# A change to a kernel

A Trainium2 kernel in Tile for eight cores. Each change is traced through the code before it is run; then its result is given, and at the end why.

## The inputs

From the reference program:

~~~python
kernel_name = 'mk_adj_resnorm_d4_adj_r2_5aefa1'
~~~

The reference program's inputs, by name, type and shape, before any split over the cores:

~~~text
x: bfloat16 [64, 128, 256]
adj: bfloat16 [64, 128, 128]
L0_gnn_W1: bfloat16 [512, 256]
L0_gnn_b1: bfloat16 [512]
L0_gnn_gamma: bfloat16 [512]
L0_gnn_beta: bfloat16 [512]
L0_gnn_W2: bfloat16 [256, 512]
L0_gnn_b2: bfloat16 [256]
L1_gnn_W_qk: bfloat16 [128, 256]
L1_gnn_W_v: bfloat16 [256, 256]
L2_gnn_Wv: bfloat16 [256, 256]
L2_gnn_bv: bfloat16 [256]
L2_gnn_aw: bfloat16 [512, 1]
L2_gnn_ab: bfloat16 [1]
L2_gnn_Wk: bfloat16 [3, 256, 256]
L2_gnn_bk: bfloat16 [3, 256]
L3_gnn_w: bfloat16 [256, 256]
L3_gnn_a: bfloat16 [256]
~~~

## The kernel

This version passes the check below.

~~~python
import concourse.bass as bass
import concourse.tile as tile
from concourse import mybir
from concourse.libnrt import (
    PhysicalAddress,
    get_dma_mask_from_physical,
    logical_to_physical_core_id,
)
from concourse.masks import make_identity
from concourse.replica_groups import CoreAddress
BF = mybir.dt.bfloat16
F16 = mybir.dt.float16
F32 = mybir.dt.float32
ALU = mybir.AluOpType
ACT = mybir.ActivationFunctionType
AX = mybir.AxisListType
EIGHT = ("core_a", "core_b", "hbm")
NG = 8
PAIRS = 4
D = 256
EPS = 1e-5
def input_shard_spec():
    return {"x": (EIGHT, None, None), "adj": (EIGHT, None, None)}
def _route_to_rank0(arm):
    node = arm.pa.node_id
    base = arm.logical - arm.logical % 8
    me = arm.pa.phys
    peer = logical_to_physical_core_id(base, node)
    addr = CoreAddress.from_physical(peer)
    return addr.pnc, addr.rid, get_dma_mask_from_physical(me, peer)
def kernel(tc, ins, outs):
    nc = tc.nc
    out = outs[0]
    V, S, G, T = nc.vector, nc.scalar, nc.gpsimd, nc.tensor
    import contextlib
    with contextlib.ExitStack() as st:
        cpool = st.enter_context(tc.sbuf_pool(name="const", bufs=1))
        gpool = st.enter_context(tc.sbuf_pool(name="graphs", bufs=1))
        wk = st.enter_context(tc.sbuf_pool(name="work", bufs=4))
        sm = st.enter_context(tc.sbuf_pool(name="small", bufs=8))
        ps = st.enter_context(tc.psum_pool(name="ps", bufs=8))
        def bank(shape, dt=F32):
            return ps.tile(shape, dt, tag="ps", name="ps")
        adj = gpool.tile([128, NG, 128], BF, name="adj")
        x = gpool.tile([128, NG, D], BF, name="x")
        adj_d = ins["adj"][:, :, :].rearrange("g c e -> c g e")
        x_d = ins["x"][:, :, :].rearrange("g c d -> c g d")
        w1 = cpool.tile([128, 4, 256], BF, name="w1")
        w2 = cpool.tile([128, 2, 512], BF, name="w2")
        gcol = cpool.tile([128, 4], BF, name="gcol")
        bcol = cpool.tile([128, 4], BF, name="bcol")
        b1c = cpool.tile([128, 4], BF, name="b1c")
        b2bc = cpool.tile([128, 256], BF, name="b2bc")
        wqk = cpool.tile([128, 256], BF, name="wqk")
        wv1 = cpool.tile([128, 2, 256], BF, name="wv1")
        wv2 = cpool.tile([128, 2, 256], BF, name="wv2")
        bvc = cpool.tile([128, 2], BF, name="bvc")
        awc = cpool.tile([128, 4], BF, name="awc")
        ab = cpool.tile([128, 1], BF, name="ab")
        wkk = cpool.tile([128, 3, 2, 256], BF, name="wkk")
        bk = cpool.tile([128, 256], BF, name="bk")
        w3 = cpool.tile([128, 2, 256], BF, name="w3")
        a3c = cpool.tile([128, 2], BF, name="a3c")
        def col(name, n):
            ap = ins[name][:] if len(ins[name].shape) == 1 else ins[name][:, :].rearrange("a b -> (a b)")
            return ap.rearrange("(k p) -> p k", p=128)
        def row(name, n):
            return ins[name][:].rearrange("(o n) -> o n", o=1).broadcast_to((128, n))
        for q in range(PAIRS):
            (nc.sync, nc.scalar)[q % 2].dma_start(out=adj[:, 2 * q:2 * q + 2, :], in_=adj_d[:, 2 * q:2 * q + 2, :])
            if q == 1:
                nc.sync.dma_start(out=x[:, 0:2, :], in_=x_d[:, 0:2, :])
                nc.scalar.dma_start(out=w1[:], in_=ins["L0_gnn_W1"][:, :].rearrange("(k p) d -> p k d", p=128))
        nc.sync.dma_start(out=w2[:], in_=ins["L0_gnn_W2"][:, :].rearrange("(k p) h -> p k h", p=128))
        nc.sync.dma_start(out=b1c[:], in_=col("L0_gnn_b1", 512))
        nc.sync.dma_start(out=gcol[:], in_=col("L0_gnn_gamma", 512))
        nc.sync.dma_start(out=bcol[:], in_=col("L0_gnn_beta", 512))
        nc.sync.dma_start(out=b2bc[:], in_=row("L0_gnn_b2", 256))
        nc.sync.dma_start(out=x[:, 2:4, :], in_=x_d[:, 2:4, :])
        nc.sync.dma_start(out=wqk[:], in_=ins["L1_gnn_W_qk"][:, :])
        nc.sync.dma_start(out=wv1[:], in_=ins["L1_gnn_W_v"][:, :].rearrange("(k p) d -> p k d", p=128))
        nc.sync.dma_start(out=x[:, 4:8, :], in_=x_d[:, 4:8, :])
        nc.sync.dma_start(out=wv2[:], in_=ins["L2_gnn_Wv"][:, :].rearrange("(k p) d -> p k d", p=128))
        nc.sync.dma_start(out=awc[:], in_=col("L2_gnn_aw", 512))
        nc.sync.dma_start(out=bvc[:], in_=col("L2_gnn_bv", 256))
        nc.sync.dma_start(out=ab[:], in_=row("L2_gnn_ab", 1))
        nc.sync.dma_start(out=w3[:], in_=ins["L3_gnn_w"][:, :].rearrange("(k p) o -> p k o", p=128))
        nc.sync.dma_start(out=a3c[:], in_=col("L3_gnn_a", 256))
        nc.sync.dma_start(out=wkk[:], in_=ins["L2_gnn_Wk"][:, :, :].rearrange("l (k p) o -> p l k o", p=128))
        V.memset(bk[:], 0.0)
        nc.sync.dma_start(out=bk[0:3, :], in_=ins["L2_gnn_bk"][:, :])
        psp = nc.sync.partition_id()
        idb = cpool.tile([128, 128], BF, name="idb")
        idh = cpool.tile([128, 128], F16, name="idh")
        idf = cpool.tile([128, 128], F32, name="idf")
        id2 = cpool.tile([128, 128], F16, name="id2")
        ones = cpool.tile([128, 128], BF, name="ones")
        onesf = cpool.tile([128, 128], F32, name="onesf")
        mhalf = cpool.tile([128, 8], F32, name="mhalf")
        make_identity(nc, idf[:])
        V.tensor_copy(idb[:], idf[:])
        V.tensor_copy(idh[:], idf[:])
        V.tensor_scalar(id2[:], idf[:], 2.0, None, op0=ALU.mult)
        V.memset(ones[:], 1.0)
        V.memset(onesf[:], 1.0)
        V.memset(mhalf[:], -0.5)
        def flat(t):
            return t.rearrange("p a b -> p (a b)")
        def scopy(o, i):
            S.copy(o, i)
        def spread(c):
            return c.broadcast_to((128, 128))
        vcopy = V.tensor_copy
        adjT = gpool.tile([128, NG, 128], BF, name="adjT")
        hT = gpool.tile([128, NG, 128], BF, name="hT")
        hN = gpool.tile([128, NG, 128], BF, name="hN")
        pT = gpool.tile([128, NG, 128], BF, name="pT")
        ra = gpool.tile([128, NG], F32, name="ra")
        def adjacency(q):
            gs = slice(2 * q, 2 * q + 2)
            pa = bank([128, 2, 128], BF)
            for i in range(2):
                T.transpose(pa[:, i, :], adj[:, 2 * q + i, :], idb[:])
            V.tensor_scalar(hN[:, gs, :], adj[:, gs, :], 0.0, None, op0=ALU.not_equal)
            V.tensor_scalar(hT[:, gs, :], pa[:], 0.0, None, op0=ALU.not_equal)
            scopy(adjT[:, gs, :], pa[:])
            yield
            pd = bank([128, 512])
            pdv = pd[:, 256:262].rearrange("p (a b) -> p a b", a=3)
            for i in range(2):
                g = 2 * q + i
                T.matmul(pd[:, 256 + i:257 + i], lhsT=hN[:, g, :], rhs=ones[:, 0:1], start=True, stop=True)
                T.matmul(pd[:, 258 + i:259 + i], lhsT=hT[:, g, :], rhs=adjT[:, g, 0:1], start=True, stop=True)
                T.matmul(pd[:, 260 + i:261 + i], lhsT=adjT[:, g, :], rhs=ones[:, 0:1], start=True, stop=True)
            yield
            gt = sm.tile([128, 2, 2], F32, name="gt")
            sf = sm.tile([128, 2, 2], F32, name="sf")
            bd = sm.tile([128, 2, 2], F32, name="bd")
            V.tensor_scalar(sf[:], pdv[:, 0:2, :], 1e-37, None, op0=ALU.max)
            V.tensor_scalar(gt[:], pdv[:, 0:2, :], 0.0, None, op0=ALU.is_gt)
            V.reciprocal(sf[:], sf[:])
            V.tensor_tensor(bd[:], sf[:], gt[:], op=ALU.mult)
            scopy(ra[:, gs], pdv[:, 2, :])
            yield
            for i in range(2):
                T.matmul(pd[:, 128 * i:128 * i + 128], lhsT=spread(bd[:, 1, i:i + 1]), rhs=idf[:], start=True, stop=True)
            hb = wk.tile([128, 2, 128], BF, name="hb", bufs=2)
            for i in range(2):
                V.scalar_tensor_tensor(hb[:, i, :], hT[:, 2 * q + i, :], bd[:, 0, i:i + 1], pd[:, 128 * i:128 * i + 128],
                                       op0=ALU.mult, op1=ALU.mult)
            yield
            for i in range(2):
                T.matmul(pd[:, 256 + 128 * i:384 + 128 * i], lhsT=hT[:, 2 * q + i, :], rhs=hb[:, i, :], start=True, stop=True)
            scopy(flat(pT[:, gs, :]), pd[:, 256:512])
            yield
        def transpose_into(dst, blocks, ident, dt, copy):
            p = bank([128, len(blocks), 128], dt)
            for i, b in enumerate(blocks):
                T.transpose(p[:, i, :], b, ident[:])
            copy(dst, flat(p[:]))
        w1T = cpool.tile([128, 2, 512], BF, name="w1T")
        w2T = cpool.tile([128, 4, 257], F16, name="w2T")
        w2r = cpool.tile([128, 4, 256], BF, name="w2r")
        w2g = cpool.tile([128, 4, 256], F16, name="w2g")
        wb = cpool.tile([128, 256], F16, name="wb")
        b1f = cpool.tile([128, 4], F32, name="b1f")
        wqkv = cpool.tile([128, 2, 384], BF, name="wqkv")
        ub = cpool.tile([128, 3, 2, 128], F16, name="ub")
        cb = cpool.tile([128, 2], F32, name="cb")
        w3c = cpool.tile([128, 2, 256], F16, name="w3c")
        xb = gpool.tile([128, NG, D], F16, name="xb")
        def weights1():
            vcopy(b1f[:], b1c[:])
            G.tensor_scalar(b2h[:], b2bc[:], 0.5, 0.0, op0=ALU.mult, op1=ALU.add)
            for k in range(2):
                transpose_into(w1T[:, k, :], [w1[:, h, k * 128:(k + 1) * 128] for h in range(4)], idb, BF,
                               (scopy, vcopy)[k])
            yield
        def weights2():
            G.tensor_copy(bvb[:], bcol[:].unsqueeze(2).to_broadcast((128, 4, 128)))
            for j in range(2):
                transpose_into(flat(w2r[:, 2 * j:2 * j + 2, :]),
                               [w2[:, k, h * 128:(h + 1) * 128] for h in (2 * j, 2 * j + 1) for k in range(2)],
                               idb, BF, scopy)
            gf = cpool.tile([128, 4], F32, name="gf")
            vcopy(gf[:], gcol[:])
            yield
            pm = bank([128, 2, 256])
            for h in range(4):
                V.tensor_scalar(w2g[:, h, :], w2r[:, h, :], gf[:, h:h + 1], None, op0=ALU.mult)
                T.matmul(pm[:, 0, :], lhsT=onh[:], rhs=w2g[:, h, :], start=h == 0, stop=h == 3)
            for h in range(4):
                T.matmul(pm[:, 1, :], lhsT=bvb[:, h, :], rhs=w2r[:, h, :], start=h == 0, stop=h == 3)
            yield
            for h in range(4):
                V.tensor_tensor(w2T[:, h, 0:256], w2g[:, h, :], pm[:, 0, :], op=ALU.subtract)
            scopy(wb[:], pm[:, 1, :])
            yield
        onh = cpool.tile([128, 128], F16, name="onh")
        V.memset(onh[:], 1.0 / 512)
        V.memset(w2T[:, :, 256:257], 1.0)
        b2h = cpool.tile([128, 256], BF, name="b2h")
        bvb = cpool.tile([128, 4, 128], BF, name="bvb")
        def weights3():
            sv = sm.tile([128, 2], F32, name="sv")
            wvr = cpool.tile([128, 2, 256], F32, name="wvr")
            for k in range(2):
                p = bank([128, 3, 128], BF)
                for j, b in enumerate([wqk[:, k * 128:(k + 1) * 128]] + [wv1[:, o, k * 128:(k + 1) * 128] for o in range(2)]):
                    T.transpose(p[:, j, :], b, idb[:])
                scopy(wqkv[:, k, 0:128], p[:, 0, :])
                S.activation(wvr[:, k, :], flat(p[:, 1:3, :]), ACT.Copy, accum_out=sv[:, k:k + 1])
            yield
            V.tensor_scalar(sv[:], sv[:], 1.0 / 256, None, op0=ALU.mult)
            for k in range(2):
                V.tensor_scalar(wqkv[:, k, 128:384], wvr[:, k, :], sv[:, k:k + 1], None, op0=ALU.subtract)
            yield
        def weights4():
            vT = cpool.tile([128, 2, 2, 256], BF, name="vT")
            for j, m in enumerate((wv2, w3)):
                transpose_into(vT[:, j, :, :].rearrange("p a b -> p (a b)"),
                               [m[:, k, o * 128:(o + 1) * 128] for o in range(2) for k in range(2)], idb, BF, scopy)
            yield
            for j in range(3):
                pu = bank([128, 2, 128])
                for k in range(2):
                    for o in range(2):
                        v = (awc[:, o:o + 1], awc[:, 2 + o:3 + o], a3c[:, o:o + 1])[j]
                        T.matmul(pu[:, k, :], lhsT=vT[:, j // 2, o, k * 128:(k + 1) * 128],
                                 rhs=spread(v), start=o == 0, stop=o == 1)
                scopy(ub[:, j, :, :], pu[:])
            pc = bank([128, 1])
            n = 0
            for o in range(2):
                for j in range(2):
                    T.matmul(pc[:], lhsT=spread(bvc[:, o:o + 1]), rhs=awc[:, 2 * j + o:2 * j + o + 1],
                             start=n == 0, stop=n == 3)
                    n += 1
            V.tensor_tensor(cb[:, 0:1], pc[:], ab[:], op=ALU.add)
            V.tensor_scalar(cb[:, 1:2], cb[:, 0:1], 0.2, None, op0=ALU.mult)
            yield
            s3 = sm.tile([128, 2], F32, name="s3")
            V.reduce_sum(s3[:], w3[:], axis=AX.X)
            V.tensor_scalar(s3[:], s3[:], 1.0 / 256, None, op0=ALU.mult)
            for k in range(2):
                V.tensor_scalar(w3c[:, k, :], w3[:, k, :], s3[:, k:k + 1], None, op0=ALU.subtract)
            yield
        fin = gpool.tile([128, NG, D], BF, name="fin")
        def power(v):
            r = sm.tile([128, 2], F32, name="rstd")
            G.tensor_tensor(r[:], v, mhalf[:, 0:2], op=ALU.pow)
            return r
        def mean_square(z):
            sq = wk.tile([128, 2, 256], BF, name="sq", bufs=2)
            ss = sm.tile([128, 2], F32, name="ss")
            for i in range(2):
                S.activation(sq[:, i, :], z[:, i, :], ACT.Square, scale=0.0625, accum_out=ss[:, i:i + 1])
            return ss
        def transposed(src, name):
            p = bank([128, 2, 2, 128], F16)
            for k in range(2):
                for i in range(2):
                    T.transpose(p[:, k, i, :], src[:, i, k * 128:(k + 1) * 128], idh[:])
            t = wk.tile([128, 2, 2, 128], F16, name=name)
            scopy(t[:].rearrange("p a b c -> p (a b c)"), p[:].rearrange("p a b c -> p (a b c)"))
            return t
        def layers(pr_):
            g0 = 2 * pr_
            gs = slice(g0, g0 + 2)
            p = bank([128, 2, 2, 128])
            for k in range(2):
                for i in range(2):
                    T.matmul(p[:, k, i, :], lhsT=x[:, g0 + i, k * 128:(k + 1) * 128], rhs=pT[:, g0 + i, :],
                             start=True, stop=True)
            pxT = wk.tile([128, 2, 256], BF, name="pxT")
            scopy(flat(pxT[:]), p[:].rearrange("p a b c -> p (a b c)"))
            for i in range(2):
                G.tensor_tensor(xb[:, g0 + i, :], x[:, g0 + i, :], b2h[:], op=ALU.add)
            yield
            rT = wk.tile([128, 4, 256], F16, name="rT", bufs=2)
            rq = wk.tile([128, 4, 256], BF, name="rq", bufs=2)
            for hh in range(2):
                p = bank([128, 2, 256])
                for j in range(2):
                    h = 2 * hh + j
                    for k in range(2):
                        T.matmul(p[:, j, :], lhsT=w1T[:, k, h * 128:(h + 1) * 128], rhs=pxT[:, k, :],
                                 start=k == 0, stop=k == 1)
                S.activation(rT[:, 2 * hh, :], p[:, 0, :], ACT.Relu, bias=b1f[:, 2 * hh:2 * hh + 1])
                V.tensor_scalar(rT[:, 2 * hh + 1, :], p[:, 1, :], b1f[:, 2 * hh + 1:2 * hh + 2], 0.0, op0=ALU.add, op1=ALU.max)
                V.tensor_tensor(rq[:, 2 * hh:2 * hh + 2, :], rT[:, 2 * hh:2 * hh + 2, :], rT[:, 2 * hh:2 * hh + 2, :], op=ALU.mult)
                yield
            rw = [bank([128, 512]) for i in range(2)]
            st_ = sm.tile([128, 2, 2], F32, name="st")
            for i in range(2):
                for h in range(4):
                    T.matmul(rw[i][:, 0:257], lhsT=rT[:, h, i * 128:(i + 1) * 128], rhs=w2T[:, h, :], start=h == 0, stop=h == 3)
                for h in range(4):
                    T.matmul(rw[i][:, 257:258], lhsT=rq[:, h, i * 128:(i + 1) * 128], rhs=ones[:, 0:1], start=h == 0, stop=h == 3)
                V.tensor_scalar(st_[:, :, i], rw[i][:, 256:258], 1.0 / 512, None, op0=ALU.mult)
            yield
            vr = sm.tile([128, 2], F32, name="vr")
            V.scalar_tensor_tensor(vr[:], st_[:, 0, :], -1.0, st_[:, 0, :], op0=ALU.mult, op1=ALU.mult)
            V.scalar_tensor_tensor(vr[:], st_[:, 1, :], EPS, vr[:], op0=ALU.add, op1=ALU.add)
            rs = power(vr[:])
            yield
            t = wk.tile([128, 2, 256], F16, name="t")
            for i in range(2):
                V.scalar_tensor_tensor(t[:, i, :], rw[i][:, 0:256], rs[:, i:i + 1], wb[:], op0=ALU.mult, op1=ALU.add)
            yield
            zp = bank([128, 2, 256])
            for i in range(2):
                T.matmul(zp[:, i, :], lhsT=id2[:], rhs=xb[:, g0 + i, :], start=True, stop=False)
                T.matmul(zp[:, i, :], lhsT=pT[:, g0 + i, :], rhs=t[:, i, :], start=False, stop=True)
            z = wk.tile([128, 2, 256], F16, name="z")
            scopy(z[:], zp[:])
            yield
            bs = sm.tile([128, 2, 6], F32, name="bs")
            mv = sm.tile([128, 2, 2], F32, name="mv")
            for i in range(2):
                V.bn_stats(bs[:, i, :], z[:, i, :])
            for i in range(2):
                V.bn_aggr(mv[:, i, :], bs[:, i, :])
            vr = sm.tile([128, 2], F32, name="vr")
            V.tensor_scalar(vr[:], mv[:, :, 1], EPS, None, op0=ALU.add)
            r = power(vr[:])
            yield
            x1 = wk.tile([128, 2, 256], F16, name="x1")
            for i in range(2):
                V.tensor_scalar(x1[:, i, :], z[:, i, :], mv[:, i, 0:1], r[:, i:i + 1], op0=ALU.subtract, op1=ALU.mult)
            yield
            xT = transposed(x1, "x1T")
            yield
            qk = wk.tile([128, 2, 128], F16, name="qk")
            b = bank([128, 512])
            for i in range(2):
                for k in range(2):
                    T.matmul(b[:, i * 128:(i + 1) * 128], lhsT=xT[:, k, i, :], rhs=wqkv[:, k, 0:128],
                             start=k == 0, stop=k == 1)
            scopy(flat(qk[:]), b[:, 0:256])
            yield
            for i in range(2):
                T.matmul(b[:, 256 + 64 * i:320 + 64 * i], lhsT=adjT[:, g0 + i, :], rhs=qk[:, i, 64:128],
                         start=True, stop=True)
            qa = wk.tile([128, 2, 64], F32, name="qa", bufs=2)
            ww = sm.tile([128, 2], F32, name="ww")
            for i in range(2):
                V.scalar_tensor_tensor(qa[:, i, :], b[:, 256 + 64 * i:320 + 64 * i], 1.0, qk[:, i, 0:64],
                                       op0=ALU.mult, op1=ALU.mult, accum_out=ww[:, i:i + 1])
            yield
            for i in range(2):
                T.matmul(b[:, 128 * i:128 * i + 128], lhsT=spread(ww[:, i:i + 1]), rhs=idf[:], start=True, stop=True)
            vp = bank([128, 2, 256])
            for i in range(2):
                for k in range(2):
                    T.matmul(vp[:, i, :], lhsT=xT[:, k, i, :], rhs=wqkv[:, k, 128:384], start=k == 0, stop=k == 1)
            mx = sm.tile([128, 2], F32, name="mx")
            V.reduce_max(mx[:], b[:, 0:256].rearrange("p (a b) -> p a b", a=2), axis=AX.X)
            wm = sm.tile([128, 2], F32, name="wm")
            V.tensor_tensor(wm[:], ww[:], mx[:], op=ALU.subtract)
            ee = sm.tile([128, 2], F32, name="ee")
            S.activation(ee[:], wm[:], ACT.Exp, scale=0.125)
            yield
            T.matmul(b[:, 384:386], lhsT=onesf[:], rhs=ee[:], start=True, stop=True)
            rr = sm.tile([128, 2], F32, name="rr")
            V.reciprocal(rr[:], b[:, 384:386])
            V.tensor_tensor(rr[:], ee[:], rr[:], op=ALU.mult)
            yield
            z = wk.tile([128, 2, 256], F16, name="z")
            for i in range(2):
                V.scalar_tensor_tensor(z[:, i, :], vp[:, i, :], rr[:, i:i + 1], x1[:, i, :],
                                       op0=ALU.mult, op1=ALU.add)
            ss = mean_square(z)
            yield
            vr = sm.tile([128, 2], F32, name="vr")
            V.tensor_scalar(vr[:], ss[:], EPS, None, op0=ALU.add)
            r = power(vr[:])
            yield
            x2 = wk.tile([128, 2, 256], F16, name="x2")
            for i in range(2):
                V.tensor_scalar(x2[:, i, :], z[:, i, :], r[:, i:i + 1], None, op0=ALU.mult)
            yield
            xT = transposed(x2, "x2T")
            yield
            b = bank([128, 512])
            for k in range(2):
                T.matmul(b[:, 0:256], lhsT=ub[:, 1, k, :], rhs=flat(xT[:, k, :, :]), start=k == 0, stop=False)
            for i in range(2):
                for k in range(2):
                    T.matmul(b[:, 128 * i:128 * i + 128], lhsT=xT[:, k, i, :], rhs=ub[:, 0, k, :], start=False, stop=i + k == 2)
            e1 = wk.tile([128, 2, 128], BF, name="e1")
            e2 = wk.tile([128, 2, 128], BF, name="e2")
            S.activation(flat(e1[:]), b[:, 0:256], ACT.Exp, bias=cb[:, 0:1])
            S.activation(flat(e2[:]), b[:, 0:256], ACT.Exp, bias=cb[:, 1:2], scale=0.2)
            y2 = wk.tile([128, 2, 256], F16, name="y2")
            yp = bank([128, 2, 256])
            for i in range(2):
                for k in range(2):
                    T.matmul(yp[:, i, :], lhsT=xT[:, k, i, :], rhs=wkk[:, 2, k, :], start=k == 0, stop=k == 1)
            yield
            V.tensor_tensor(e1[:], e1[:], e2[:], op=ALU.max)
            al = wk.tile([128, 2, 128], BF, name="al")
            V.tensor_tensor(al[:], e1[:], adjT[:, gs, :], op=ALU.mult)
            scopy(y2[:], yp[:])
            yield
            for i in range(2):
                T.matmul(b[:, i:1 + i], lhsT=al[:, i, :], rhs=ones[:, 0:1], start=True, stop=True)
            ri = sm.tile([128, 2], F32, name="ri")
            rib = sm.tile([128, 2], BF, name="rib")
            V.tensor_scalar(ri[:], b[:, 0:2], 1e-12, None, op0=ALU.add)
            with nc.allow_low_precision(reason="row scale of a bf16 matrix"):
                V.reciprocal(rib[:], ri[:])
            yield
            for i in range(2):
                T.matmul(b[:, 256 + 128 * i:384 + 128 * i], lhsT=spread(rib[:, i:i + 1]), rhs=idb[:], start=True, stop=True)
            tr = wk.tile([128, 2, 128], BF, name="tr")
            V.tensor_tensor(tr[:], b[:, 256:512].rearrange("p (a b) -> p a b", a=2), al[:], op=ALU.mult)
            yield
            y1 = wk.tile([128, 2, 256], F16, name="y1")
            yp = bank([128, 2, 256])
            for i in range(2):
                for k in range(2):
                    T.matmul(yp[:, i, :], lhsT=xT[:, k, i, :], rhs=wkk[:, 1, k, :], start=k == 0, stop=False)
                T.matmul(yp[:, i, :], lhsT=tr[:, i, :], rhs=y2[:, i, :], start=False, stop=True)
            scopy(y1[:], yp[:])
            yield
            yp = bank([128, 2, 256])
            for i in range(2):
                T.matmul(yp[:, i, :], lhsT=ones[:], rhs=bk[:], start=True, stop=False)
                for k in range(2):
                    T.matmul(yp[:, i, :], lhsT=xT[:, k, i, :], rhs=wkk[:, 0, k, :], start=False, stop=False)
                T.matmul(yp[:, i, :], lhsT=tr[:, i, :], rhs=y1[:, i, :], start=False, stop=True)
            z = wk.tile([128, 2, 256], F16, name="z")
            zs = sm.tile([128, 2], F32, name="zs")
            for i in range(2):
                V.scalar_tensor_tensor(z[:, i, :], yp[:, i, :], 0.0, x2[:, i, :], op0=ALU.max, op1=ALU.add,
                                       accum_out=zs[:, i:i + 1])
            ss = mean_square(z)
            yield
            vr = sm.tile([128, 2], F32, name="vr")
            zm = sm.tile([128, 2], F32, name="zm")
            V.tensor_scalar(zm[:], zs[:], 1.0 / 256, None, op0=ALU.mult)
            V.scalar_tensor_tensor(vr[:], zm[:], -1.0, zm[:], op0=ALU.mult, op1=ALU.mult)
            V.scalar_tensor_tensor(vr[:], vr[:], EPS, ss[:], op0=ALU.add, op1=ALU.add)
            r = power(vr[:])
            yield
            x3 = wk.tile([128, 2, 256], F16, name="x3")
            for i in range(2):
                V.tensor_scalar(x3[:, i, :], z[:, i, :], zm[:, i:i + 1], r[:, i:i + 1], op0=ALU.subtract, op1=ALU.mult)
            yield
            xT = transposed(x3, "x3T")
            yield
            b = bank([128, 512])
            for k in range(2):
                T.matmul(b[:, 0:256], lhsT=ub[:, 2, k, :], rhs=flat(xT[:, k, :, :]), start=k == 0, stop=False)
            for i in range(2):
                for k in range(2):
                    T.matmul(b[:, 128 * i:128 * i + 128], lhsT=xT[:, k, i, :], rhs=ub[:, 2, k, :], start=False, stop=i + k == 2)
            th = wk.tile([128, 2, 128], F32, name="th")
            S.activation(flat(th[:]), b[:, 0:256], ACT.Tanh, scale=0.125)
            e1 = wk.tile([128, 2, 128], BF, name="e1")
            e2 = wk.tile([128, 2, 128], BF, name="e2")
            S.activation(e1[:], th[:], ACT.Exp, scale=8.0)
            S.activation(e2[:], th[:], ACT.Exp, scale=0.8)
            xw = wk.tile([128, 2, 256], F16, name="xw")
            yp = bank([128, 2, 256])
            for i in range(2):
                for k in range(2):
                    T.matmul(yp[:, i, :], lhsT=xT[:, k, i, :], rhs=w3c[:, k, :], start=k == 0, stop=k == 1)
            yield
            V.tensor_tensor(e1[:], e1[:], e2[:], op=ALU.max)
            al = wk.tile([128, 2, 128], BF, name="al")
            V.tensor_tensor(al[:], e1[:], adjT[:, gs, :], op=ALU.mult)
            scopy(xw[:], yp[:])
            yield
            z = wk.tile([128, 2, 256], F16, name="z")
            up = bank([128, 2, 256])
            for i in range(2):
                T.matmul(b[:, i:i + 1], lhsT=al[:, i, :], rhs=ones[:, 0:1], start=True, stop=True)
            for i in range(2):
                T.matmul(up[:, i, :], lhsT=al[:, i, :], rhs=xw[:, i, :], start=True, stop=True)
            rt = sm.tile([128, 2], F32, name="rt")
            V.reciprocal(rt[:], b[:, 0:2])
            V.tensor_tensor(rt[:], rt[:], ra[:, gs], op=ALU.mult)
            yield
            for i in range(2):
                V.scalar_tensor_tensor(z[:, i, :], up[:, i, :], rt[:, i:i + 1], x3[:, i, :], op0=ALU.mult, op1=ALU.add)
            ss = mean_square(z)
            yield
            vr = sm.tile([128, 2], F32, name="vr")
            V.tensor_scalar(vr[:], ss[:], EPS, None, op0=ALU.add)
            r = power(vr[:])
            yield
            for i in range(2):
                V.tensor_scalar(fin[:, g0 + i, :], z[:, i, :], r[:, i:i + 1], None, op0=ALU.mult)
            yield
            send(pr_)
            yield
            yield
            yield
            store(pr_)
        gat = gpool.tile([128, 8, NG, D], BF, name="gat")
        out_v = out[:, :, :].rearrange("(r g) c d -> c r g d", r=8)
        cc = st.enter_context(tc.collective(replica_groups=[list(range(8))], sems=PAIRS, shared_outs=[gat[:]]))
        started = []
        def send(p):
            gs = slice(2 * p, 2 * p + 2)
            for arm in tc.SwitchCoreId([mybir.EngineType.Pool], n=128):
                if arm.logical % 8 == 0:
                    if not started:
                        cc.wait_entry_barrier(synchronizes=[])
                    inc = 0
                    for rk in range(1, 8):
                        peer = logical_to_physical_core_id(arm.logical + rk, arm.pa.node_id)
                        inc += bin(get_dma_mask_from_physical(peer, arm.pa.phys)).count("1")
                    cc.wait_inc(cc.sems[p], inc, acquire=[gat[:, :, gs, :]])
                else:
                    pnc, rid, mask = _route_to_rank0(arm)
                    cc.remote_dma(gat[:, arm.logical % 8, gs, :], fin[:, gs, :], remote_sem=cc.sems[p],
                                  pid=pnc, routing_id=rid, dma_engine_mask=mask)
            started.append(p)
        def store(p):
            gs = slice(2 * p, 2 * p + 2)
            with tc.If(psp == 0):
                nc.sync.dma_start(out=out_v[:, 0, gs, :], in_=fin[:, gs, :])
                for g in range(2 * p, 2 * p + 2):
                    nc.sync.dma_start(out=out_v[:, 1:8, g, :], in_=gat[:, 1:8, g, :])
        SKEW = 6
        plan = [(0.0, 0, weights1()), (0.5, 1, weights2()), (5.0, 3, weights3()), (9.0, 6, weights4())]
        for pr_ in range(PAIRS):
            plan.append((-5.0 + 2.0 * pr_, 10 + pr_, adjacency(pr_)))
            plan.append((1.0 + SKEW * pr_, 20 + pr_, layers(pr_)))
        while plan:
            t, n, gen = min(plan, key=lambda e: e[:2])
            plan.remove((t, n, gen))
            try:
                next(gen)
                plan.append((t + 1, n, gen))
            except StopIteration:
                pass
~~~

## The check

Each version is built for the chip and then run in the instruction-level simulator with its race detector on. The run must end, and the outputs must be finite and agree with the reference within bounds. A version can fail by a data race, a semaphore race, a deadlock, NaN or inf, wrong values, a read of memory that it has not written, or a refusal by the build. The simulator fills memory that was never written with NaN and refuses most reads of bytes that still belong to an earlier tile. Tile gives a tile its slot at its first write; tiles of one tag take their slots in the order in which the code first writes them, while other ready work may be reordered; a deadlock over slots is found when the kernel is built.

## Change 1, to the kernel above

~~~diff
--- before.py
+++ after.py
@@ -97,10 +97,10 @@
         ones = cpool.tile([128, 128], BF, name="ones")
         onesf = cpool.tile([128, 128], F32, name="onesf")
         mhalf = cpool.tile([128, 8], F32, name="mhalf")
-        make_identity(nc, idf[:])
-        V.tensor_copy(idb[:], idf[:])
-        V.tensor_copy(idh[:], idf[:])
-        V.tensor_scalar(id2[:], idf[:], 2.0, None, op0=ALU.mult)
+        make_identity(nc, idb[:])
+        V.tensor_copy(idf[:], idb[:])
+        V.tensor_copy(idh[:], idb[:])
+        V.tensor_scalar(id2[:], idb[:], 2.0, None, op0=ALU.mult)
         V.memset(ones[:], 1.0)
         V.memset(onesf[:], 1.0)
         V.memset(mhalf[:], -0.5)
@@ -525,7 +525,7 @@
                 nc.sync.dma_start(out=out_v[:, 0, gs, :], in_=fin[:, gs, :])
                 for g in range(2 * p, 2 * p + 2):
                     nc.sync.dma_start(out=out_v[:, 1:8, g, :], in_=gat[:, 1:8, g, :])
-        SKEW = 6
+        SKEW = 0
         plan = [(0.0, 0, weights1()), (0.5, 1, weights2()), (5.0, 3, weights3()), (9.0, 6, weights4())]
         for pr_ in range(PAIRS):
             plan.append((-5.0 + 2.0 * pr_, 10 + pr_, adjacency(pr_)))
~~~

### Trace

1. Hunks.
 - Hunk 1: `make_identity` now fills `idb` (BF16 SBUF). `idf` (F32), `idh` and `id2` (F16) are then derived from `idb`. All are [128,128] tiles in `const`, bufs=1.
 - Hunk 2: `SKEW` goes from 6 to 0. The key `1.0 + SKEW * pr_` decides the code order of the four `layers` generators. That touches `pT`, `adjT`, the weights, tag `ps` (8 banks), `rT`/`rq` (bufs=2), the other `wk` tags (4) and the `sm` tags (8).

2. Hunk 1: do the identities keep their values, and are they written before use? They hold 0, 1 and 2, all exact in BF16, F16 and F32. `V.tensor_copy(idf[:], idb[:])` only widens, and all operands are in SBUF. `idb` is filled before its three readers, and all four tiles before the `while plan` loop. The body of `make_identity` is not printed, so its handling of a BF16 target is left open; nothing printed forbids it. Closed by `make_identity(nc, idb[:])` standing first.

3. Start keys after hunk 2. `layers(0..3)` all start at 1.0 with n=20..23; before, they started at 1, 7, 13 and 19. `adjacency(0..3)` still start at -5, -3, -1 and 1 with n=10..13. Each `next` emits one segment, and the next key is one higher. `adjacency` has five segments, and `scopy(flat(pT[:, gs, :]), pd[:, 256:512])` is in the fifth, at start+4:
 - pair 0: t=-1
 - pair 1: t=1
 - pair 2: t=3
 - pair 3: t=5

4. Does each `layers` read `pT` after that? The first segment has `rhs=pT[:, g0 + i, :]`, emitted at t=1.
 - Pair 0: written at -1, safe.
 - Pair 1: written at (1, 11), read at (1, 21); the smaller n goes first, safe.
 - Pair 2: read at (1, 22), write at (3, 12). The reader precedes the writer in the traced code.
 - Pair 3: read at (1, 23), write at (5, 13), again reversed.

 Under the old value, pair 2 read at 13 and pair 3 at 19, well after their writes.

5. Could something else have written `pT[:, 4:8, :]`, or could scheduling repair the order? `pT` is one `gpool` tile, and its only writer is the `scopy` in `adjacency`. Pairs 0 and 1 write columns 0:4, so the tile already has its slot, but graphs 4..7 are untouched. Tile draws dependencies from the order of accesses as traced, so a read traced ahead of a write makes the write wait for the read. The matmul for g=4 therefore cannot receive the later value. It reads bytes that are still the simulator's fill. This follows from the code order on every schedule.

6. Weights under the new order.
 - `w1T`, `b1f` and `b2h` come at 0.0, before 1.0.
 - `w2T` and `wb` finish at 2.5; `w2T` is read at t=4 and `wb` at t=6.
 - `wqkv` finishes at 6, read at t=11.
 - `weights4` starts at 9, and its `ub`, `cb` and `w3c` are done by 11, before their readers.

 These close.

7. Would slots deadlock first, at build? `rT` and `rq` have two slots, and four pairs first write them at t=2. Pairs 2 and 3 wait for pairs 0 and 1 to finish their `rw` matmuls at t=4. Banks then held: two `p` each for pairs 2 and 3, plus `pd` of pair 3, five in all. Three remain, and pair 0's `rw` needs two. Its matmuls run, `rT`/`rq` of pair 0 are released, pair 2 drains its two `p`, and pair 1 gets its `rw`. No cycle.

8. At t=4 the eight `rw` banks plus `pd` of pair 3 make nine. `pd` is released after `adjacency(3)`'s fifth segment, which needs no new bank, so the last `rw` only waits. `weights3` at t=5 wants a bank that an `rw` gives up after `t` at t=6. Its vector instruction on `sv` is traced before those readers, but they do not depend on it and ready work may be reordered. Closed on that ground, with some residual doubt.

9. Later peaks: `b` plus `vp` across four pairs is 8 banks, `b` plus `yp` is 8, and `b` plus `up` is 8. `z`, `e1` and `al` have four slots for four pairs in lockstep, each freed before its next use. `send` still runs p=0..3 in order, with `cc.sems[p]` separate per pair. These close.

10. Weighing: the identity change is value-neutral. The certain fault is that `layers(2)` and `layers(3)` read `pT` for graphs 4..7 before any write. A slot deadlock at build is possible but was not found. NaN in the output would be the consequence of that same read, met later. The forecast is a failure by a read of never-written memory, first at pair 2's opening matmul.

Verdict before the run: it reads memory that it has not written, or goes out of bounds (chance of passing: 3 in 100).

### Result

The version read memory that it had not written, or went out of bounds.

~~~text
concourse.bass_interp.WorkerFailure: Worker process crashed during simulation: 1 (exit code 1), 2 (exit code 1), 3 (exit code 1), 4 (exit code 1), 5 (exit code 1), 6 (exit code 1), 8 (exit code 1)
Worker 1 raised RuntimeError: Attempt to read data for sbuf tensor pT_173 (id: 34) accessed memory that's uninitialized
(The other workers' errors are in this exception's `raised`, and on stderr.)
~~~

## Trying a fix

Steps 4 and 5 found this: the uninitialized `pT_173` of worker 1 is `pT`, read for pairs 2 and 3 before their fifth adjacency segments. The repair must put those writes first; earlier adjacency keys do so and keep `SKEW = 0`.

~~~diff
--- before.py
+++ after.py
@@ -529,5 +529,5 @@
         plan = [(0.0, 0, weights1()), (0.5, 1, weights2()), (5.0, 3, weights3()), (9.0, 6, weights4())]
         for pr_ in range(PAIRS):
-            plan.append((-5.0 + 2.0 * pr_, 10 + pr_, adjacency(pr_)))
+            plan.append((-9.0 + 2.0 * pr_, 10 + pr_, adjacency(pr_)))
             plan.append((1.0 + SKEW * pr_, 20 + pr_, layers(pr_)))
         while plan:
~~~

The fifth adjacency segments now fall at -5, -3, -1 and 1, and (1, 13) sorts before (1, 20), so every `pT` write is traced before its read. No `pd` remains beside the eight `rw` banks. The later `b` plus `vp` peak stays at eight. The residual risk is a slot cycle around two-slot `rT` and `rq`, or a fault in the bunched sends; neither shows in the count. Chance of passing: 90 in 100.

The patched version passed the check.

The pass confirms that adjacency keys starting at -9.0 order every `pT` write ahead of its read, with `SKEW = 0` and the BF16 identity source kept; the patched version was not run on a chip. It cures the fault. It gives up the later start of all four adjacency generators, although pairs 0 and 1 were already in order. Starting `layers` at 5.0 would order the same reads. Neither hunk was run alone.

## Why change 1 failed

The deciding rule is that Tile tracks dependencies in traced order, so a write traced after a read waits for that read and cannot feed it. In the passing kernel `SKEW = 6` protected these lines: the reads fell at 1, 7, 13 and 19, each behind its own pair's write at -1, 1, 3 and 5. A chip would be harmed (not run): its matmuls would take stale SBUF bytes for graphs 4 to 7.

The trace in hindsight. Step 4 decided it, with step 5 showing there is no other writer. Step 1 has one false count: it gives every `wk` tag other than `rT` and `rq` four slots, but `hb`, `sq` and `qa` are also made with `bufs=2`. The slip does not touch the cause, though steps 7 to 9 never checked those three tags for slots.

The runs settle the doubts. The first failure came during simulation, so the slot deadlock that steps 7 to 9 looked for did not occur at build. The patched version keeps all four `layers` in lockstep and passed, so no deadlock arises there either, and `rT` and `rq` get by with two slots.

Step 2 left the body of `make_identity` open. The patched version keeps the BF16 `idb` target, so the build accepts it and the outputs stay within bounds. Step 8 rested partly on the scheduler reordering ready work, which the section on the check allows.

To carry over. When a change alters the start keys of generators whose emission order is the trace order, recompute for every pair the key of each producer's writing segment and of its consumer's first read; a read traced before its only write cannot be rescued by Tile's dependency tracking.
